# A change to a kernel

A Trainium2 kernel in raw Bass. Each change is traced through the code before it is run; then its result is given, and at the end why.

## The inputs

From the reference program:

~~~python
kernel_name = 'mk_seq_preln_d4_jaxref_r8_61da82'
~~~

The reference program's inputs, by name, type and shape:

~~~text
L0_attn_x: float32 [4, 512, 128]
L0_attn_Wq: float32 [128, 128]
L0_attn_Wk: float32 [128, 128]
L0_attn_Wv: float32 [256, 128]
L0_attn_Wg: float32 [256, 128]
L0_attn_Wgk1: float32 [32, 128]
L0_attn_Wgk2: float32 [128, 32]
L0_attn_bgk2: float32 [128]
L0_attn_Wout: float32 [128, 256]
L0_attn_rms_w: float32 [64]
L0_ffn_w_gate: float32 [16, 128]
L0_ffn_w1_e: float32 [16, 64, 128]
L0_ffn_w3_e: float32 [16, 64, 128]
L0_ffn_w2_e: float32 [16, 128, 64]
L0_ffn_w1_s: float32 [128, 128]
L0_ffn_w3_s: float32 [128, 128]
L0_ffn_w2_s: float32 [128, 128]
L1_attn_q_a: float32 [16, 128, 64]
L1_attn_q_b: float32 [16, 64, 8]
L1_attn_k_a: float32 [16, 128, 64]
L1_attn_k_b: float32 [16, 64, 8]
L1_attn_v_w: float32 [128, 128]
L1_attn_v_b: float32 [128]
L1_attn_o_w: float32 [128, 128]
L1_attn_o_b: float32 [128]
L1_ffn_up: float32 [8, 256, 128]
L1_ffn_gate: float32 [8, 256, 128]
L1_ffn_down: float32 [8, 128, 256]
L1_ffn_router: float32 [8, 128]
L1_ffn_w_up_s: float32 [256, 128]
L1_ffn_w_gate_s: float32 [256, 128]
L1_ffn_w_down_s: float32 [128, 256]
L2_attn_ln1_g: float32 [128]
L2_attn_ln1_b: float32 [128]
L2_attn_ln2_g: float32 [128]
L2_attn_ln2_b: float32 [128]
L2_attn_ca_sub_w: float32 [2, 384, 128]
L2_attn_ca_Wl_w: float32 [1, 2]
L2_attn_ca_W_w: float32 [384, 128]
L2_attn_ca_B_w: float32 [384, 128]
L2_attn_ca_sub_b: float32 [2, 384]
L2_attn_ca_Wl_b: float32 [1, 2]
L2_attn_ca_W_b: float32 [384]
L2_attn_ca_B_b: float32 [384]
L2_attn_cp_sub_w: float32 [2, 128, 128]
L2_attn_cp_Wl_w: float32 [1, 2]
L2_attn_cp_W_w: float32 [128, 128]
L2_attn_cp_B_w: float32 [128, 128]
L2_attn_cp_sub_b: float32 [2, 128]
L2_attn_cp_Wl_b: float32 [1, 2]
L2_attn_cp_W_b: float32 [128]
L2_attn_cp_B_b: float32 [128]
L2_attn_cf_sub_w: float32 [2, 512, 128]
L2_attn_cf_Wl_w: float32 [1, 2]
L2_attn_cf_W_w: float32 [512, 128]
L2_attn_cf_B_w: float32 [512, 128]
L2_attn_cf_sub_b: float32 [2, 512]
L2_attn_cf_Wl_b: float32 [1, 2]
L2_attn_cf_W_b: float32 [512]
L2_attn_cf_B_b: float32 [512]
L2_attn_cm_sub_w: float32 [2, 128, 512]
L2_attn_cm_Wl_w: float32 [1, 2]
L2_attn_cm_W_w: float32 [128, 512]
L2_attn_cm_B_w: float32 [128, 512]
L2_attn_cm_sub_b: float32 [2, 128]
L2_attn_cm_Wl_b: float32 [1, 2]
L2_attn_cm_W_b: float32 [128]
L2_attn_cm_B_b: float32 [128]
L2_ffn_w1_w: float32 [512, 128]
L2_ffn_w1_s: float32 [512]
L2_ffn_w2_w: float32 [512, 128]
L2_ffn_w2_s: float32 [512]
L2_ffn_h1_w: float32 [512, 512]
L2_ffn_h1_s: float32 [512]
L2_ffn_h2_w: float32 [512, 512]
L2_ffn_h2_s: float32 [512]
L2_ffn_w3_w: float32 [128, 512]
L2_ffn_w3_s: float32 [128]
L3_attn_Wq: float32 [1024, 128]
L3_attn_bq: float32 [1024]
L3_attn_Wk: float32 [1024, 128]
L3_attn_bk: float32 [1024]
L3_attn_Wv: float32 [1024, 128]
L3_attn_bv: float32 [1024]
L3_attn_Wo: float32 [128, 1024]
L3_attn_bo: float32 [128]
L3_ffn_wg: float32 [128, 8]
L3_ffn_w1: float32 [8, 128, 512]
L3_ffn_b1: float32 [8, 512]
L3_ffn_w2: float32 [8, 512, 128]
L3_ffn_b2: float32 [8, 128]
~~~

## The kernel

This version passes the check below. Parts that the changes do not touch are left out, as marked.

~~~python
from contextlib import ExitStack
import concourse.bass as bass
from concourse import mybir
import numpy as np
STAGES = (0, 1, 2, 3, 4, 5, 6, 7)
ALU = mybir.AluOpType
ACT = mybir.ActivationFunctionType
AX = mybir.AxisListType
F32 = mybir.dt.float32
F32R = mybir.dt.float32r
BF16 = mybir.dt.bfloat16
U32 = mybir.dt.uint32
P = 128
B, S, D = 4, 512, 128
TPC = S // P
# ... lines 16 to 32 left out
    def wait(self, n=None):
# ... lines 34 to 39 left out
class Shared:
    def __init__(self, nc, ctx, weights, extra):
# ... lines 42 to 47 left out
        self.sems, self.old_sems, self.fresh, self.stale = ExitStack(), ExitStack(), [], []
# ... lines 49 to 60 left out
    def stage_over(self):
        self.old_sems.close()
        self.old_sems, self.sems = self.sems, ExitStack()
# ... lines 64 to 71 left out
    def spare(self, ctx, name, stage, n):
# ... lines 73 to 78 left out
        return ctx.enter_context(self.nc.sbuf_tensor(name, [P, n], F32))[:, :]
# ... lines 80 to 97 left out
    def __init__(self, sh, ctx, tag, ps=None, src=None, keep=None, affine=None, split=False):
# ... lines 99 to 103 left out
        self.sh, self.ps, self.keep, self.affine = sh, ps, keep, affine
# ... lines 105 to 203 left out
class SplitWeights:
    def __init__(self, sh, ctx, tag, pieces):
        self.nc, self.tag, self.pieces, self.parts = sh.nc, tag, pieces, []
        for n, piece in enumerate(pieces):
            self.parts.append([ctx.enter_context(sh.nc.sbuf_tensor(f"{tag}_w{n}_{m}", [P, piece.shape[1]], F32R))
                               for m in ("hi", "lo")])
        self.s_hi, self.s_lo = sh.sem(f"{tag}_w_hi_ready"), sh.sem(f"{tag}_w_lo_ready")
    def scalar(self, which=None):
        for n in which or range(len(self.pieces)):
            self.nc.scalar.copy(self.parts[n][0][:, :], self.pieces[n]).then_inc(self.s_hi, 1)
# ... lines 214 to 218 left out
def ranks(nc, st, rank, s, before, gt, eq, parts=(0, 1, 2)):
# ... lines 220 to 242 left out
def gated_linear_attention(sh, stage, heads=4, dk=32, dv=64, rank=32, gate_norm=32.0, rms_eps=1e-5):
# ... lines 244 to 249 left out
    with ExitStack() as ctx:
        sb = lambda m, shape, dt=F32: ctx.enter_context(nc.sbuf_tensor(f"{tag}_{m}", shape, dt))
        sem = lambda m: sh.sem(f"{tag}_{m}")
        bank = lambda m, n=1: ctx.enter_context(nc.psum_tensor(f"{tag}_{m}", [P, n, S], F32))
# ... lines 254 to 275 left out
        turn = sb("wait_carrier", [P, 1])
# ... lines 277 to 290 left out
        s_y, s_x = sem("y_ready"), sem("x_updated")
# ... lines 292 to 322 left out
        part = lambda k: slice(k * TPC * heads // 2, (k + 1) * TPC * heads // 2)
# ... lines 324 to 335 left out
        block = ctx.enter_context(nc.Block())
        @block.sync
        def _(sp):
            sh.load_next(sp, stage)
            for c in range(B):
                if c < 2:
                    sp.wait_ge(s_cleared, c + 1)
                sp.wait_ge(s_qk, 2 * c + 1)
                for h in range(heads):
                    rows = slice(h * dk, (h + 1) * dk)
                    sp.dma_start(qx[rows, c % 2, h, :], qT[rows, c % 2, :]).then_inc(s_qx[c % 2], 16)
# ... lines 347 to 407 left out
        def _(pe):
# ... lines 409 to 524 left out
            def project_out(c):
# ... lines 526 to 532 left out
                last.then_inc(s_y, 1)
# ... lines 534 to 539 left out
            def project_half(k):
# ... lines 541 to 547 left out
                last.then_inc(s_y, 1)
# ... lines 549 to 581 left out
        def _(act):
# ... lines 583 to 651 left out
            def turned_o(c):
                act.wait_ge(s_ogT, c + 1)
                if c:
                    act.wait_ge(s_y, c)
                for k in range(2):
                    nc.scalar.copy(ogT[:, k, :], ps_o[:, k, :]).then_inc(s_ogTs, 1)
            def turned_half(k):
                act.wait_ge(s_ogT, B + k)
                if k == 0:
                    act.wait_ge(s_y, B - 1)
# ... lines 662 to 704 left out
        def _(dve):
# ... lines 706 to 722 left out
            def gate_input(c):
                dve.wait_ge(s_zp, c + 1)
                nc.vector.tensor_tensor(by_chunk(z[:, :]), by_chunk(odd_bank("z", c)),
                                        w["bgk2"].unsqueeze(1).broadcast_to([P, TPC, P]), ADD).then_inc(s_z, 1)
# ... lines 727 to 827 left out
            def gated(c):
# ... lines 829 to 831 left out
                nc.vector.tensor_tensor(by_head(og[:, :, :]),
                                        ps_o[:, :, :].rearrange("p k (i h e) -> p (k i h) e", h=heads, e=dv),
                                        rrms[:, :].unsqueeze(2).broadcast_to([P, TPC * heads, dv]), MUL).then_inc(s_on, 1)
# ... lines 835 to 837 left out
            def residual(c):
                dve.wait_ge(s_y, c + 1)
                nc.vector.tensor_tensor(sh.x[:, tiles(c), :], sh.x[:, tiles(c), :],
                                        odd_bank("y", c).rearrange("p (t d) -> p t d", t=TPC), ADD).then_inc(s_x, 1)
# ... lines 842 to 859 left out
            def residual_half(k):
                dve.wait_ge(s_y, B + k)
                ts = slice((B - 1) * TPC + k * TPC // 2, (B - 1) * TPC + (k + 1) * TPC // 2)
                nc.vector.tensor_tensor(sh.x[:, ts, :], sh.x[:, ts, :],
                                        odd_bank("y", B - 1, k).rearrange("p (t d) -> p t d", t=TPC)[:, two(k), :],
                                        ADD).then_inc(s_x, 1)
# ... lines 866 to 920 left out
def route_groups(nc, st, part, s, comb, before, gt, eq, small, groups=4, top_groups=2, top=4):
# ... lines 922 to 947 left out
    if part in (2, 3, 4):
# ... lines 949 to 958 left out
def routed_ffn(sh, stage, n_exp, f_exp, f_shared, score_func, route, part_steps):
# ... lines 960 to 965 left out
    K, LAG, DEEP = 3 * n_exp, 3, 4
    with ExitStack() as ctx:
        sb = lambda n, shape, dt=F32: ctx.enter_context(nc.sbuf_tensor(f"{tag}_{n}", shape, dt))
        sem = lambda n: sh.sem(f"{tag}_{n}")
        bank = lambda n, shape=(P, S), dt=F32: ctx.enter_context(nc.psum_tensor(f"{tag}_{n}", list(shape), dt))
# ... lines 971 to 974 left out
        ps_route = bank("route")
# ... lines 976 to 983 left out
        hidden = sb("hidden", [P, DEEP, S])
# ... lines 985 to 988 left out
        parts = parts_wide[:, :, 0:K].rearrange("p t (a e) -> p t a e", a=3)
# ... lines 990 to 995 left out
        before = sb("before", [P, n_exp, n_exp], BF16)
# ... lines 997 to 1003 left out
        s_gated, s_hidden = sem("gated_done"), sem("hidden_ready")
        s_hi, s_lo = sem("hidden_hi_ready"), sem("hidden_lo_ready")
        s_down, s_yT, s_turned, s_x = sem("down_done"), sem("yT_copied"), sem("y_turned"), sem("x_updated")
        block = ctx.enter_context(nc.Block())
# ... lines 1008 to 1013 left out
        def _(sp):
            sh.load_next(sp, stage)
        @block.gpsimd
        def _(pool):
            nc.gpsimd.memset(pick[:, :], 0.0).then_inc(s_pick, 1)
            for part in range(3):
                pool.wait_ge(s_pick, part + 1)
                nc.gpsimd.affine_select(out=pick[:, :], in_=pick[:, :], compare_op=ALU.not_equal, fill=1.0,
                                        base=-part * n_exp, pattern=[[-1, n_exp]],
                                        channel_multiplier=1).then_inc(s_pick, 1)
            make_before(nc, pool, before, n_exp, s_before)
            ln.rstd_of(pool, 0)
            split.gpsimd(pool, range(2))
            ln.rstd_of(pool, 1)
            ln.rstd_of(pool, 2)
            split.gpsimd(pool, range(2, 3))
            ln.rstd_of(pool, 3)
            split.gpsimd(pool, range(3, 6))
            for n in range(total):
                if n % UPP == 0 and n < units - 2 * UPP:
                    block_no = n // UPP + 2
                    split.gpsimd(pool, range(3 * block_no, 3 * block_no + 3))
                pool.wait_ge(s_hi, n + 1)
                nc.gpsimd.tensor_tensor(hid_lo[:, n % DEEP, :], hidden[:, n % DEEP, :],
                                        hid_hi[:, n % DEEP, :].bitcast(F32), ALU.subtract).then_inc(s_lo, 1)
        @block.tensor
        def _(pe):
# ... lines 1041 to 1048 left out
            def gate_up(n):
                c, u = divmod(n, units)
                if n >= 2:
                    pe.wait_ge(s_hidden, n - 1)
# ... lines 1053 to 1072 left out
            def turn_parts(c):
# ... lines 1074 to 1076 left out
                if c >= 2:
                    pe.wait_ge(s_x, c - 1)
# ... lines 1079 to 1081 left out
            def down(n):
                c, u = divmod(n, units)
                pe.wait_ge(s_lo, n + 1)
                if n == 0:
                    pe.wait_ge(ln.ready, B)
                if u == 0 and c >= 1:
                    pe.wait_ge(s_yT, c)
                us = slice(u % UPP * P, (u % UPP + 1) * P)
                if c == 0 and u % UPP == 0:
                    pe.wait_ge(split.s_lo, u // UPP * 3 + 3)
                w_hi, w_lo = split.parts[u // UPP * 3 + 2]
                nc.tensor.matmul(ps_yT[:, :], w_hi[:, us], hid_hi[:, n % DEEP, :], start=(u == 0), stop=False)
                nc.tensor.matmul(ps_yT[:, :], w_lo[:, us], hid_hi[:, n % DEEP, :], start=False, stop=False)
                nc.tensor.matmul(ps_yT[:, :], w_hi[:, us], hid_lo[:, n % DEEP, :], start=False,
                                 stop=(u == units - 1)).then_inc(s_down, 1)
# ... lines 1097 to 1122 left out
        def _(act):
# ... lines 1124 to 1134 left out
            def high(n):
                act.wait_ge(s_hidden, n + 1)
                if n >= DEEP:
                    act.wait_ge(s_down, n - DEEP + 1)
                nc.scalar.copy(hid_hi[:, n % DEEP, :], hidden[:, n % DEEP, :]).then_inc(s_hi, 1)
            def take_y(c):
                act.wait_ge(s_down, (c + 1) * units)
# ... lines 1142 to 1161 left out
        def _(dve):
# ... lines 1163 to 1171 left out
            def update(c):
                dve.wait_ge(s_turned, c + 1)
                nc.vector.tensor_tensor(sh.x[:, tiles(c), :], sh.x[:, tiles(c), :],
                                        ps_route[:, :].rearrange("p (t d) -> p t d", t=TPC), ALU.add).then_inc(s_x, 1)
# ... lines 1176 to 1181 left out
            nc.vector.tensor_copy(sel[:, :, :].rearrange("p u f -> p (u f)").rearrange("p (e f) -> p e f", e=n_exp),
                                  pick[:, :].unsqueeze(2).broadcast_to([P, n_exp, f_exp])).then_inc(s_sel, 1)
# ... lines 1184 to 1192 left out
            for n in range(total):
# ... lines 1194 to 1197 left out
                if u < n_shared:
                    nc.vector.tensor_tensor(hidden[:, n % DEEP, :], silu[:, n % 2, :], ps_up[n % 2][:, :],
                                            ALU.mult).then_inc(s_hidden, 1)
                else:
# ... lines 1202 to 1204 left out
                    nc.vector.tensor_tensor(hidden[:, n % DEEP, :], gated[:, n % 2, :], ps_comb[n % 2][:, :],
                                            ALU.mult).then_inc(s_hidden, 1)
# ... lines 1207 to 1216 left out
def ternary_ffn(sh, stage, hid=512):
    nc, w, tag = sh.nc, sh.w(stage), f"s{stage}"
    n = hid // P
    with ExitStack() as ctx:
        sb = lambda m, shape, dt=F32: ctx.enter_context(nc.sbuf_tensor(f"{tag}_{m}", shape, dt))
        sem = lambda m: sh.sem(f"{tag}_{m}")
        bank = lambda m, shape=(P, S): ctx.enter_context(nc.psum_tensor(f"{tag}_{m}", list(shape), F32))
        ps_a = [bank(f"a{i}") for i in range(2)]
        ps_b = [bank(f"b{i}") for i in range(2)]
        ps_y = [bank(f"y{i}", (P, TPC, D)) for i in range(2)]
        ps_t = [bank(f"t{i}") for i in range(2)]
# ... lines 1228 to 1240 left out
        s_y, s_x = sem("y_summed"), sem("x_updated")
# ... lines 1242 to 1246 left out
        block = ctx.enter_context(nc.Block())
        @block.sync
        def _(sp):
            sh.load_next(sp, stage)
            if clear:
                sp.wait_ge(s_empty, 3)
                sp.dma_start(sh.disp[0:SLOTS7].rearrange("(p r) d -> p r d", p=P), empty[:, :, :]).then_inc(
                    sh.slots_cleared, 16)
                sp.dma_start(sh.outs[0:2 * T].rearrange("(p r) d -> p r d", p=P), empty[:, :, 0:D]).then_inc(
                    sh.slots_cleared, 16)
                sp.wait_ge(sh.slots_cleared, 32)
        @block.gpsimd
        def _(pool):
            ln.rstd_of(pool, 0)
            split.gpsimd(pool, range(2 + n))
            for c in range(B):
                if c == 2 and clear:
                    nc.gpsimd.iota(empty_i[:, :], pattern=[[1, SLOTS7 // P]], base=T,
                                   channel_multiplier=SLOTS7 // P).then_inc(s_empty, 1)
                    nc.gpsimd.memset(empty[:, :, 0:D], 0.0).then_inc(s_empty, 1)
                    pool.wait_ge(s_empty, 2)
                    nc.gpsimd.tensor_copy(empty[:, :, D], empty_i[:, :]).then_inc(s_empty, 1)
                if c + 1 < B:
                    ln.rstd_of(pool, c + 1)
                for i, h in enumerate((h0, h1)):
                    if c == 0 and i == 1:
                        split.gpsimd(pool, range(2 + n, 2 + 2 * n))
                    for k in range(n):
                        pool.wait_ge(s_hi[i], c * n + k + 1)
                        nc.gpsimd.tensor_tensor(lo[i][:, k, :], h[:, k, :], hi[i][:, k, :].bitcast(F32),
                                                ALU.subtract).then_inc(s_lo[i], 1)
        @block.tensor
        def _(pe):
            pe.sem_inc(s_p1, 1)
            pe.sem_inc(s_y, 1)
# ... lines 1282 to 1284 left out
            for c in range(B):
# ... lines 1286 to 1321 left out
                pe.wait_ge(s_x, 1 + c)
# ... lines 1323 to 1328 left out
                last.then_inc(s_y, 1)
        @block.scalar
        def _(act):
            act.wait_ge(sh.wsem[stage], 16)
            split.scalar(range(2))
            ln.copied(act, 0)
            split.scalar(range(2, 2 + n))
            for c in range(B):
                for f in range(n):
                    act.wait_ge(s_up, c * n + f + 1)
                    nc.scalar.activation(silu[:, f % 2, :], ps_a[f % 2][:, :], ACT.Silu,
                                         scale=w["w1_s"][:, f:f + 1]).then_inc(s_silu, 1)
                if c + 1 < B:
                    ln.copied(act, c + 1)
                if c == 0:
                    split.scalar(range(2 + n, 2 + 2 * n))
                for s_sum, first, ps, out, scale, s_out in ((s_p1, 1, ps_a, h1, w["h1_s"], s_h1),
                                                            (s_p2, 0, ps_b, h2, w["h2_s"], s_h2)):
                    for f in range(n):
                        act.wait_ge(s_sum, first + c * n + f + 1)
                        if s_out is s_h2 and f == 0:
                            act.wait_ge(s_y, 1 + c)
                        nc.scalar.activation(out[:, f, :], ps[f % 2][:, :], ACT.Gelu,
                                             scale=scale[:, f:f + 1]).then_inc(s_out, 1)
        @block.vector
        def _(dve):
            dve.sem_inc(s_h0, 1)
            dve.sem_inc(s_x, 1)
# ... lines 1357 to 1366 left out
            for c in range(B):
# ... lines 1368 to 1385 left out
                dve.wait_ge(s_y, 1 + c + 1)
                nc.vector.tensor_tensor(sh.x[:, tiles(c), :], sh.x[:, tiles(c), :], ps_y[0][:, :, :],
                                        ALU.add).then_inc(s_x, 1)
QUADS = H8 // 4
# ... lines 1390 to 1420 left out
        for name, lag, part in TEMPLATE:
# ... lines 1422 to 1431 left out
def causal_attention(sh, stage, ctx, ln, probs, p1, p2, po, pm, wst, qk_bias, s_wst, wv, wo, v_bias, o_bias, scale,
# ... lines 1433 to 1458 left out
    s_oT, s_oTs, s_y, s_x = sem("o_transposed"), sem("oT_in_sbuf"), sem("y_ready"), sem("x_updated")
# ... lines 1460 to 1463 left out
    block = ctx.enter_context(nc.Block())
# ... lines 1465 to 1470 left out
    def _(sp):
        if extra:
            sp.dma_start(extra[0], extra[1]).then_inc(extra[2], 16)
        sh.load_next(sp, stage)
    @block.gpsimd
    def _(pool):
# ... lines 1477 to 1490 left out
        for c in range(B):
            ts = slice(c * TPC, (c + 1) * TPC)
            nc.gpsimd.tensor_tensor(resid[:, ts, :], resid[:, ts, :],
                                    o_bias.unsqueeze(1).broadcast_to([P, TPC, D]), ALU.add).then_inc(s_bias, 1)
# ... lines 1495 to 1511 left out
        if hs is not None:
            for c in range(B):
                ts = slice(c * TPC, (c + 1) * TPC)
                pool.wait_ge(s_x, c + 1)
                nc.gpsimd.tensor_tensor(sh.x[:, ts, :], sh.x[:, ts, :], hs[:, ts, :], ALU.add)
    @block.tensor
    def _(pe):
# ... lines 1519 to 1587 left out
        def turn(q):
            pe.wait_ge(s_oq, q + 1)
            for i in range(TPC):
                last = nc.tensor.transpose(po[:, i * P:(i + 1) * P], oq[:, i * P:(i + 1) * P], sh.ident[:, :])
            last.then_inc(s_turn, 1)
# ... lines 1593 to 1598 left out
        def project_out(item):
# ... lines 1600 to 1602 left out
            last.then_inc(s_y, 1)
# ... lines 1604 to 1624 left out
    def _(act):
        before_scalar(act)
        act.wait_ge(s_setup, SETUP)
        for item in plan:
            if item[0] in ("q", "k"):
                q, k = item[1], "qk".index(item[0])
                g = q % QUADS
                act.wait_ge(s_proj, 2 * q + k + 1)
                if q:
                    act.wait_ge(s_stack, 2 * (q - 1) + k + 1)
                nc.scalar.activation(low[:, k, :], pm[:, :], ACT.Identity, bias=low_bias[:, k, g:g + 1],
                                     scale=sel[:, k:k + 1]).then_inc(s_low, 1)
            elif item[0] == "exp_done":
                _, q, r = item
                n = EXPS * q + r
                act.wait_ge(s_sc, n + 1)
                if r == 0 and q >= 2:
                    act.wait_ge(s_pv, q - 1)
                if r < 4:
                    nc.scalar.activation(probs[:, q % 2, r, :], p2[n % 2][:, :], ACT.Exp, scale=scale).then_inc(s_exp, 1)
                else:
                    half = slice((r - 4) * S, (r - 3) * S)
                    nc.scalar.activation(probs[:, q % 2, 4, half].rearrange("p (b n) -> p b n", b=2),
                                         p2[n % 2][:, :].rearrange("p (b n) -> p b n", b=2)[:, :, 0:2 * P],
                                         ACT.Exp, scale=scale).then_inc(s_exp, 1)
            elif item[0] == "pv_done":
                act.wait_ge(s_pv, item[1] + 1)
                nc.scalar.copy(oq[:, :], po[:, :]).then_inc(s_oq, 1)
            elif item[0] == "oT_done":
                act.wait_ge(s_oT, item[1] + 1)
                nc.scalar.copy(oT, pm[:, :]).then_inc(s_oTs, 1)
    @block.vector
    def _(dve):
# ... lines 1658 to 1670 left out
        else:
            st.did(nc.vector.tensor_copy(bias[:, 0, :], qk_bias[:, 0:QUADS]))
            st.then(nc.vector.tensor_tensor(bias[:, 1, :], qk_bias[:, QUADS:2 * QUADS],
                                            one[:, :].broadcast_to([P, QUADS]), ALU.add))
# ... lines 1675 to 1681 left out
        for item in plan:
# ... lines 1683 to 1689 left out
            elif item[0] == "v_done":
# ... lines 1691 to 1694 left out
                nc.vector.tensor_tensor(v32[:, c % 2, :, :, 0:HD8],
                                        pm[:, :].rearrange("p (i h d) -> p i h d", i=TPC, h=H8),
                                        v_bias.rearrange("p (h d) -> p h d", h=H8).unsqueeze(1).broadcast_to(
# ... lines 1698 to 1716 left out
            elif item[0] == "norm":
# ... lines 1718 to 1725 left out
                nc.vector.tensor_tensor(
                    o[:, :, 32 * g:32 * g + 32].rearrange("p t (x d) -> p t x d", x=4), quad[:, :, :, 0:HD8],
                    recip[:, :, :].unsqueeze(3).broadcast_to([P, TPC, 4, HD8]), ALU.mult).then_inc(s_norm, 1)
            elif item[0] == "y_done":
                d = item[1]
                dve.wait_ge(s_y, d + 1)
                dve.wait_ge(s_bias, d + 1)
                ts = slice(d * TPC, (d + 1) * TPC)
                nc.vector.tensor_tensor(resid[:, ts, :], resid[:, ts, :],
                                        pm[:, :].rearrange("p (t d) -> p t d", t=TPC), ALU.add).then_inc(s_x, 1)
def low_rank_attention(sh, stage):
    nc, w, tag = sh.nc, sh.w(stage), f"s{stage}"
    R = 64
    with ExitStack() as ctx:
        bank = lambda m, shape=(P, S): ctx.enter_context(nc.psum_tensor(f"{tag}_{m}", list(shape), F32))
# ... lines 1741 to 1748 left out
        def factors_tensor(pe):
            for k in range(2):
                rows = slice(k * R, (k + 1) * R)
# ... lines 1752 to 1757 left out
        def factors_scalar(act):
            act.wait_ge(s_zero, 2)
            for k in range(2):
                act.wait_ge(s_prod, k + 1)
                nc.scalar.copy(wst[0][:, k, :, 0:3, :], p2[k][:, 0:D].rearrange("p (h d) -> p h d", h=H8).unsqueeze(
                    2).broadcast_to([P, H8, 3, HD8])).then_inc(s_whi, 1)
            ln.scalar(act)
        def weights_vector(dve):
            ln.vector(dve)
            dve.wait_ge(sh.wsem[stage], 16)
            for k in range(2):
                dve.wait_ge(s_whi, k + 1)
                nc.vector.tensor_tensor(wst[1][:, k, :, 0:3, :],
                                        p2[k][:, 0:D].rearrange("p (h d) -> p h d", h=H8).unsqueeze(2).broadcast_to(
# ... lines 1772 to 1785 left out
def generated_attention(sh, stage):
    nc, w, tag = sh.nc, sh.w(stage), f"s{stage}"
    width = sum(n for _, n in L2_SEGMENTS)
    with ExitStack() as ctx:
        bank = lambda m, shape=(P, S): ctx.enter_context(nc.psum_tensor(f"{tag}_{m}", list(shape), F32))
# ... lines 1791 to 1806 left out
        def three_times(k):
            return gen["ca_w"][:, k * D:(k + 1) * D].rearrange("p (h d) -> p h d", h=H8).unsqueeze(
                2).broadcast_to([P, H8, 3, HD8])
# ... lines 1810 to 1822 left out
        def tanh_scalar(act):
# ... lines 1824 to 1826 left out
            for k, (name, m) in enumerate(L2_SEGMENTS):
                for i, sub in enumerate((w["sub0"], sub1)):
# ... lines 1829 to 1856 left out
def generated_mlp(sh, stage, hid=512):
# ... lines 1858 to 1860 left out
    with ExitStack() as ctx:
        sb = lambda m, shape, dt=F32: ctx.enter_context(nc.sbuf_tensor(f"{tag}_{m}", shape, dt))
        sem = lambda m: sh.sem(f"{tag}_{m}")
        bank = lambda m, shape=(P, S): ctx.enter_context(nc.psum_tensor(f"{tag}_{m}", list(shape), F32))
        ps_h = [bank(f"h{i}") for i in range(4)]
        ps_y = [bank(f"y{i}", (P, TPC, D)) for i in range(2)]
        ps_t = [bank(f"t{i}") for i in range(2)]
        ln = LayerNorm(sh, ctx, tag, ps_t, src=sh.hs, affine=(w["ln2_g"], w["ln2_b"]))
        h = sb("h", [P, 4, S])
        s_h, s_gelu, s_y, s_x, s_bias = (sem("h_summed"), sem("h_ready"), sem("y_summed"), sem("x_updated"),
                                         sem("bias_added"))
        block = ctx.enter_context(nc.Block())
        @block.gpsimd
        def _(pool):
            for c in range(B):
                ln.rstd_of(pool, c)
            for c in range(B):
                pool.wait_ge(ln.s_xn, (c + 1) * TPC)
                ts = slice(c * TPC, (c + 1) * TPC)
                nc.gpsimd.tensor_tensor(sh.x[:, ts, :], sh.x[:, ts, :],
                                        gen["cm_b"].unsqueeze(1).broadcast_to([P, TPC, D]), ALU.add).then_inc(s_bias, 1)
        @block.tensor
        def _(pe):
            pe.sem_inc(s_y, 1)
            ln.turned(pe, 0)
            for c in range(B):
                pe.wait_ge(ln.ready, c + 1)
                for f in range(n):
                    pe.wait_ge(s_gelu, 1 + c * n + f)
                    nc.tensor.matmul(ps_h[f][:, :], gen["cf_w"][:, f * P:(f + 1) * P], sh.xnT[:, cols(c)],
                                     start=True, stop=True).then_inc(s_h, 1)
                if c + 1 < B:
                    ln.turned(pe, c + 1)
                pe.wait_ge(s_x, 1 + c)
                for k in range(n):
                    pe.wait_ge(s_gelu, 4 + c * n + k + 1)
                    for i in range(TPC):
                        last = nc.tensor.matmul(ps_y[0][:, i, :], h[:, k, i * P:(i + 1) * P],
                                                gen["cm_w"][:, k * D:(k + 1) * D], start=(k == 0 and i == 0),
                                                stop=(k == n - 1), skip_group_check=True)
                last.then_inc(s_y, 1)
        @block.scalar
        def _(act):
            act.sem_inc(s_gelu, 4)
            ln.copied(act, 0)
            for c in range(B):
                for f in range(n):
                    act.wait_ge(s_h, c * n + f + 1)
                    if f == 0:
                        act.wait_ge(s_y, 1 + c)
                    nc.scalar.activation(h[:, f, :], ps_h[f][:, :], ACT.Gelu_apprx_tanh,
                                         bias=gen["cf_b"][:, f:f + 1]).then_inc(s_gelu, 1)
                    if f == 1 and c + 1 < B:
                        ln.copied(act, c + 1)
        @block.vector
        def _(dve):
            dve.sem_inc(s_x, 1)
            ln.stats_of(dve, 0)
            for c in range(B):
                if c + 1 < B:
                    ln.stats_of(dve, c + 1)
                ln.scaled(dve, c)
            for c in range(B):
                dve.wait_ge(s_bias, c + 1)
                dve.wait_ge(s_y, 1 + c + 1)
                nc.vector.tensor_tensor(sh.x[:, tiles(c), :], sh.x[:, tiles(c), :], ps_y[0][:, :, :],
                                        ALU.add).then_inc(s_x, 1)
# ... lines 1928 to 1930 left out
        sh.hs = ctx.enter_context(nc.sbuf_tensor("hs", [P, NT, D], F32))
# ... lines 1932 to 1957 left out
def full_attention(sh, stage, heads=16, dh=64):
# ... lines 1959 to 1962 left out
    with ExitStack() as ctx:
        sb = lambda m, shape, dt=F32: ctx.enter_context(nc.sbuf_tensor(f"{tag}_{m}", shape, dt))
        sem = lambda m: sh.sem(f"{tag}_{m}")
        bank = lambda m, n=1: ctx.enter_context(nc.psum_tensor(f"{tag}_{m}", [P, n, S], F32))
        pj = [bank(f"odd_jobs{i}")[:, 0, :] for i in range(2)]
        p1, p2 = bank("for_max", 2), bank("scores", 2)
        both = bank("pv_and_sums", 2)
# ... lines 1970 to 1996 left out
        s_y, s_x, s_bias = sem("y_summed"), sem("x_updated"), sem("o_bias_added")
# ... lines 1998 to 2000 left out
        fills = {item: k for k, item in enumerate(odd)}
        chunks = [(m, half) for half in range(2) for m in WEIGHTS]
        split_at = {chunk: k + 1 for k, chunk in enumerate(chunks)}
        block = ctx.enter_context(nc.Block())
        def emptied(item):
# ... lines 2006 to 2014 left out
            return s_x, TPC * item[1] + item[2] + 1
        def max_bank(g, j):
            return both if g == 0 and j % 2 else p1
        def split_product(out, stationary, moving):
            for part, (a, b) in enumerate(((0, 0), (1, 0), (0, 1))):
# ... lines 2020 to 2022 left out
        def _(sp):
            sh.load_next(sp, stage)
        @block.gpsimd
        def _(pool):
            def add_bias(c):
                pool.wait_ge(ln.s_xn, (c + 1) * TPC)
                pool.wait_ge(s_bo, 1)
                ts = slice(c * TPC, (c + 1) * TPC)
                nc.gpsimd.tensor_tensor(sh.x[:, ts, :], sh.x[:, ts, :],
                                        bo[:, :].unsqueeze(1).broadcast_to([P, TPC, D]), ALU.add).then_inc(s_bias, 1)
            def low_weights(k):
                m, half = chunks[k]
                at = slice(half * S, (half + 1) * S)
# ... lines 2036 to 2065 left out
        def _(pe):
            pe.wait_ge(sh.wsem[stage], 16)
            for k in range(PAIRS):
                last = nc.tensor.matmul(po[:, 0:D], w["bv"][:, k:k + 1].broadcast_to([P, P]),
# ... lines 2070 to 2076 left out
            for item in plan:
# ... lines 2078 to 2080 left out
                elif what == "proj":
# ... lines 2082 to 2084 left out
                    m, at = WEIGHTS[k], slice(n * P, (n + 1) * P)
# ... lines 2086 to 2089 left out
                elif what == "v":
# ... lines 2091 to 2095 left out
                    rows, at = slice(i * P, (i + 1) * P), slice(half * S, (half + 1) * S)
                    split_product(ps, (x_hi[:, c % 2, rows], x_lo[:, c % 2, rows]),
                                  (w_hi["wv"][:, at], w_lo["wv"][:, at])).then_inc(s_v, 1)
                elif what == "max":
# ... lines 2100 to 2106 left out
                    for x in range(2):
                        rows = slice(x * dh, (x + 1) * dh)
# ... lines 2109 to 2117 left out
                elif what == "sc":
                    _, g, j = item
                    at, slot = slice(j * P, (j + 1) * P), g % SLOTS
# ... lines 2121 to 2126 left out
                    for part in range(4):
                        for x in range(2):
                            rows = slice(x * dh, (x + 1) * dh)
# ... lines 2130 to 2162 left out
                elif what == "out":
# ... lines 2164 to 2169 left out
                    last.then_inc(s_y, 1)
        @block.scalar
        def _(act):
            act.wait_ge(sh.wsem[stage], 16)
            for m, half in chunks:
                at = slice(half * S, (half + 1) * S)
# ... lines 2176 to 2212 left out
        def _(dve):
            for item in plan:
# ... lines 2215 to 2222 left out
                elif what == "scaled":
# ... lines 2224 to 2227 left out
                    if item[1] == 0:
# ... lines 2229 to 2231 left out
                        nc.vector.tensor_copy(pick[:, :], any_of[:, :].broadcast_to([P, P])).then_inc(s_const, 1)
# ... lines 2233 to 2252 left out
                elif what == "recip":
                    _, g, j = item
                    at = slice(j * P, (j + 1) * P)
# ... lines 2256 to 2259 left out
                elif what == "norm":
# ... lines 2261 to 2264 left out
                    if c and n == 0:
                        dve.wait_ge(s_y, TPC * c)
                    nc.vector.tensor_tensor(oT[:, n, :], po, recip[:, :], ALU.mult).then_inc(s_norm, 1)
                elif what == "out":
                    _, c, i = item
                    t = c * TPC + i
                    dve.wait_ge(s_y, t + 1)
                    dve.wait_ge(s_bias, c + 1)
                    nc.vector.tensor_tensor(sh.x[:, t, :], sh.x[:, t, :], pj[fills[item] % 2][:, 0:D],
                                            ALU.add).then_inc(s_x, 1)
def dispatched_ffn(sh, stage, n_exp=8, hid=512, top=2):
    nc, w, tag = sh.nc, sh.w(stage), f"s{stage}"
    cap = top * (-(-T // n_exp))
    slots = n_exp * cap
    U = top * NT
    n_up, n_slot = hid // P, cap // P
    assert cap == S
    GROUP, K16 = 4, top * n_exp
    with ExitStack() as ctx:
        sb = lambda m, shape, dt=F32: ctx.enter_context(nc.sbuf_tensor(f"{tag}_{m}", shape, dt))
        sem = lambda m: sh.sem(f"{tag}_{m}")
        bank = lambda m: ctx.enter_context(nc.psum_tensor(f"{tag}_{m}", [P, S], F32))
        ps_t = [bank(f"turned{i}") for i in range(2)]
        ps_up = [bank(f"up{i}") for i in range(2)]
        ps_y = [bank(f"y{i}") for i in range(2)]
        ps_route, ps_count = [bank("route"), ps_up[0]], [bank("count"), ps_up[1]]
        ROW = D + 1
        disp, outs = sh.disp, sh.outs
        assert slots == SLOTS7
        xn = sb("xn", [P, NT, ROW])
        ln = LayerNorm(sh, ctx, tag, ps_t, keep=xn[:, :, 0:D])
        token_i = sb("token_int", [P, NT], mybir.dt.int32)
        slot_i = sb("slot_int", [P, n_slot], mybir.dt.int32)
        slot = sb("slot", [P, n_slot])
        slot_first = sb("first_slots", [P, n_exp])
        second = sb("second_choice", [P, n_exp, n_slot])
        place = sb("place", [P, 2, n_slot])
        place_i = sb("place_int", [P, 2, n_slot], U32)
        tri = sb("tri", [P, P], BF16)
        ones = sb("ones", [P, P], BF16)
        before = sb("before", [P, n_exp, n_exp])
# ... lines 2306 to 2313 left out
        chosen = sb("chosen", [P, NT, top, n_exp], BF16)
        slot_of = sb("slot_in_expert", [P, NT, top, n_exp])
        run = sb("counts_so_far", [P, top, n_exp])
        limit = sb("slot_limit", [P, n_exp])
        kept, picked = sb("kept", [P, NT, n_exp]), sb("picked", [P, NT, n_exp])
        weighted = sb("weighted", [P, NT, top, n_exp])
# ... lines 2320 to 2324 left out
        rows = sb("rows", [P, 3, n_slot, ROW])
        rowsT = sb("rowsT", [P, 2, S])
        hidden = sb("hidden", [P, 2, n_up, S])
        y = sb("y", [P, 2, n_slot, D])
        back = sb("back", [P, U, D])
        w1, w2 = sb("w1", [P, n_exp * hid]), sb("w2", [P, n_exp * hid])
        b2 = sb("b2", [P, n_exp * D])
# ... lines 2332 to 2339 left out
        s_up, s_hidden, s_down, s_y = sem("up_done"), sem("hidden_ready"), sem("down_done"), sem("y_ready")
        s_out, s_x = [sem(f"y_stored{i}") for i in range(2)], sem("x_steps")
        s_back = [sem(f"rows_back{i}") for i in range(U // GROUP)]
        groups = [k * B + c for c in range(B) for k in range(top)]
        block = ctx.enter_context(nc.Block())
        @block.sync
        def _(sp):
            sh.load_next(sp, stage)
            n = n_exp * hid
            sp.dma_start(w1[:, :], sh.extra[stage][:, 0:n]).then_inc(s_w1, 16)
            sp.dma_start(w2[:, :], sh.extra[stage][:, n:2 * n]).then_inc(s_w2, 16)
            sp.dma_start(b2[:, :], sh.extra[stage][:, 2 * n:]).then_inc(s_w2, 16)
            sp.wait_ge(s_put, 16 * U)
            for e in range(n_exp):
                if e >= 3:
                    sp.wait_ge(s_turn, e - 2)
                    sp.wait_ge(s_placed, e - 2)
                sp.dma_start(rows[:, e % 3, :, :], disp[e * cap:(e + 1) * cap].rearrange(
                    "(t p) d -> p t d", p=P)).then_inc(s_rows[e % 3], 16)
            for half in s_out:
                sp.wait_ge(half, 16 * n_slot * n_exp // 2)
            for g in groups:
# ... lines 2362 to 2367 stand in the diff
            nc.gpsimd.memset(ones[:, :], 1.0).then_inc(s_const, 1)
            nc.gpsimd.memset(tri[:, :], 1.0).then_inc(s_const, 1)
            nc.gpsimd.memset(run[:, 1, :], 0.0).then_inc(s_const, 1)
            nc.gpsimd.iota(spare_i[:, :], pattern=[[P, U]], base=slots, channel_multiplier=1).then_inc(s_const, 1)
            nc.gpsimd.iota(token_i[:, :], pattern=[[P, NT]], base=0, channel_multiplier=1).then_inc(s_number, 1)
            nc.gpsimd.iota(slot_i[:, :], pattern=[[P, n_slot]], base=0, channel_multiplier=1).then_inc(s_number, 1)
            ln.rstd_of(pool, 1)
            make_before(nc, pool, before, n_exp, s_before)
            pool.wait_ge(s_const, 4)
# ... lines 2377 to 2381 left out
                nc.gpsimd.indirect_dma_start(disp, bass.IndirectOffsetOnAxis(ap=idx[:, u:u + 1], axis=0),
                                             xn[:, u % NT, :], None).then_inc(s_put, 16)
            pool.wait_ge(sh.slots_cleared, 32)
            for c in range(B):
                pool.wait_ge(s_idx, c + 1)
                for t in range(c * TPC, (c + 1) * TPC):
                    put(t)
            pool.wait_ge(s_second, 1)
            for t in range(NT):
# ... lines 2391 to 2398 stand in the diff
        def _(pe):
            pe.wait_ge(sh.wsem[stage], 16)
            def route(c):
                logits = ps_route[c % 2][:, 0:TPC * n_exp].rearrange("p (t e) -> p t e", t=TPC)
                pe.wait_ge(ln.ready, c + 1)
                if c >= 2:
                    pe.wait_ge(s_less, c - 1)
                for i, t in enumerate(range(c * TPC, (c + 1) * TPC)):
                    last = nc.tensor.matmul(logits[:, i, :], sh.xnT[:, t * P:(t + 1) * P], w["wg"],
                                            start=True, stop=True)
                last.then_inc(s_logits, 1)
            def count(c):
# ... lines 2411 to 2415 left out
                ps, n = ps_count[c % 2], TPC * K16
# ... lines 2417 to 2432 left out
            def turn(e):
                pe.wait_ge(s_rows[e % 3], 16 * (e // 3 + 1))
                if e >= 2:
                    pe.wait_ge(s_rowsT, e - 1)
                for i in range(n_slot):
                    last = nc.tensor.transpose(ps_t[e % 2][:, i * P:(i + 1) * P], rows[:, e % 3, i, 0:D], sh.ident[:, :])
                last.then_inc(s_turn, 1)
            def up(e):
                pe.wait_ge(s_rowsT, e + 1)
                for f in range(n_up):
                    m = e * n_up + f
                    if m >= 2:
                        pe.wait_ge(s_hidden, m - 1)
                    nc.tensor.matmul(ps_up[m % 2][:, :], w1[:, m * P:(m + 1) * P], rowsT[:, e % 2, :],
                                     start=True, stop=True).then_inc(s_up, 1)
            def down(e):
                pe.wait_ge(s_hidden, (e + 1) * n_up)
                if e >= 2:
                    pe.wait_ge(s_y, e - 1)
                for i in range(n_slot):
                    for f in range(n_up):
                        m = e * n_up + f
# ... lines 2455 to 2470 stand in the diff
            act.wait_ge(sh.wsem[stage], 16)
            for c in range(B):
                ln.copied(act, c)
                act.wait_ge(s_less, c + 1)
                mine = probs[:, c * TPC:(c + 1) * TPC, :]
                nc.scalar.activation(mine, mine, ACT.Exp).then_inc(s_exp, 1)
            for e in range(n_exp):
                act.wait_ge(s_turn, e + 1)
                if e >= 2:
                    act.wait_ge(s_up, (e - 1) * n_up)
                nc.scalar.copy(rowsT[:, e % 2, :], ps_t[e % 2][:, :]).then_inc(s_rowsT, 1)
                for f in range(n_up):
                    m = e * n_up + f
                    act.wait_ge(s_up, m + 1)
                    if e >= 2 and f == 0:
                        act.wait_ge(s_down, e - 1)
                    nc.scalar.activation(hidden[:, e % 2, f, :], ps_up[m % 2][:, :], ACT.Relu,
                                         bias=w["b1"][:, m:m + 1]).then_inc(s_hidden, 1)
        @block.vector
        def _(dve):
            st = Steps(dve, s_route, 0, ROUTE_DISPATCH_STEPS)
            wide = lambda a: a.unsqueeze(2).broadcast_to([P, a.shape[1], n_exp])
            every = lambda a, n: a.unsqueeze(1).broadcast_to([P, n] + list(a.shape[1:]))
            def less_max(c):
                dve.wait_ge(s_logits, c + 1)
                ts = slice(c * TPC, (c + 1) * TPC)
                logits = ps_route[c % 2][:, 0:TPC * n_exp].rearrange("p (t e) -> p t e", t=TPC)
                st.then(nc.vector.tensor_reduce(stat[:, ts], logits, AX.X, ALU.max))
                nc.vector.tensor_tensor(probs[:, ts, :], logits, wide(stat[:, ts]), ALU.subtract).then_inc(s_less, 1)
            def choose(c):
                ts = slice(c * TPC, (c + 1) * TPC)
# ... lines 2502 to 2509 left out
                for k in range(top):
# ... lines 2511 to 2513 left out
            def keep(ts, k):
                n = ts.stop - ts.start
                us = slice(k * NT + ts.start, k * NT + ts.stop)
# ... lines 2517 to 2525 left out
            def give_slots(c):
                ts = slice(c * TPC, (c + 1) * TPC)
                dve.wait_ge(s_count, c + 1)
                within = ps_count[c % 2][:, 0:TPC * K16].rearrange("p (t k e) -> p t k e", t=TPC, k=top)
                st.then(nc.vector.tensor_tensor(slot_of[:, ts, :, :], within, every(run[:, :, :], TPC), ALU.add))
                st.did(nc.vector.tensor_tensor(run[:, :, :], run[:, :, :], ps_count[c % 2][:, TPC * K16:(TPC + 1) * K16].rearrange(
                    "p (k e) -> p k e", k=top), ALU.add))
# ... lines 2533 to 2562 left out
            keep(slice(0, NT), 1).then_inc(s_second, 1)
            dve.wait_ge(s_second, 1)
            by_choice = lambda a: a.rearrange("p (k t) -> p t k", k=top)
            st.then(nc.vector.tensor_tensor(weighted[:, :, :, :], chosen[:, :, :, :],
                                            probs[:, :, :].unsqueeze(2).broadcast_to([P, NT, top, n_exp]), ALU.mult))
# ... lines 2568 to 2570 left out
            for k in range(top):
# ... lines 2572 to 2577 left out
            at = Steps(dve, s_place, 0, 2 + n_exp)
            n_first = slot_first[:, :].unsqueeze(2).broadcast_to([P, n_exp, n_slot])
            at.then(nc.vector.tensor_tensor(second[:, :, :], slot[:, :].unsqueeze(1).broadcast_to([P, n_exp, n_slot]),
                                            n_first, ALU.is_ge))
            at.then(nc.vector.tensor_scalar(second[:, :, :], second[:, :, :], float(T), None, ALU.mult))
            dve.wait_ge(s_w2, 32)
            for e in range(n_exp):
                dve.wait_ge(s_rows[e % 3], 16 * (e // 3 + 1))
                if e >= 2:
# ... lines 2587 to 2596 stand in the diff
                    dve.wait_ge(s_back[u // GROUP], 16)
                if u >= NT:
                    dve.wait_ge(s_x, n - GROUP + 1)
                nc.vector.scalar_tensor_tensor(out=sh.x[:, u % NT, :], in0=back[:, u, :], scalar=gate[:, u:u + 1],
                                               in1=sh.x[:, u % NT, :], op0=ALU.mult, op1=ALU.add).then_inc(s_x, 1)
ROUTE_DISPATCH_STEPS = 96
def program(nc, x_in, weights, extra, out):
    with ExitStack() as ctx:
        sh = Shared(nc, ctx, weights, extra)
        sem = lambda n: ctx.enter_context(nc.semaphore(n))
        s_x, s_zero, s_id, s_half, s_out = (sem("x_loaded"), sem("ident_cleared"), sem("ident_made"),
                                            sem("mhalf_made"), sem("x_stored"))
        with nc.Block() as block:
            @block.sync
            def _(sp):
                for c in range(B):
                    sp.dma_start(sh.x[:, c * TPC:(c + 1) * TPC, :],
                                 x_in[c].rearrange("(t p) d -> p t d", p=P)).then_inc(s_x, 16)
                sh.load_weights(sp, list(weights)[0])
                sp.wait_ge(s_x, 16 * B)
            @block.gpsimd
            def _(pool):
                nc.gpsimd.memset(sh.mhalf[:, :], -0.5).then_inc(s_half, 1)
                for n, m in enumerate((sh.ident, sh.identb)):
                    nc.gpsimd.memset(m[:, :], 0.0).then_inc(s_zero, 1)
# ... lines 2622 to 2638 stand in the diff
    3: lambda sh, s: routed_ffn(sh, s, 8, 256, 256, ACT.Copy, route_top1, ROUTE_TOP1_STEPS),
    2: low_rank_attention,
    4: generated_block,
    5: ternary_ffn,
    6: full_attention,
    7: dispatched_ffn,
}
def _t(a):
    import numpy as np
# ... lines 2648 to 2653 left out
def _stacked(v):
    import numpy as np
    parts = np.zeros((2, QUADS, 4, 4, HD8), v.dtype)
    parts[:, :, :, 0:3, :] = v.reshape(2, QUADS, 4, 1, HD8)
    return parts.reshape(2 * QUADS, P).T
def _rows(v):
    import numpy as np
    return np.broadcast_to(v.reshape(1, -1), (P, v.size))
def _layout(stage, a):
    import numpy as np
    cat = lambda *parts: np.concatenate(parts, axis=1)
# ... lines 2665 to 2668 left out
    if stage == 1:
        down = cat(_fold(_t(a["w2_s"])), _fold(a["w2_e"].transpose(0, 2, 1).reshape(-1, D)))
        return [("router", _t(a["w_gate"])), ("gate", cat(_t(a["w1_s"]), _t(a["w1_e"]))),
                ("up", cat(_t(a["w3_s"]), _t(a["w3_e"]))), ("down", down)]
# ... lines 2673 to 2677 left out
    if stage == 3:
        down = cat(_fold(_t(a["w_down_s"])), _fold(a["down"].transpose(0, 2, 1).reshape(-1, D)))
        return [("router", _t(a["router"])), ("gate", cat(_t(a["w_gate_s"]), _t(a["gate"]))),
                ("up", cat(_t(a["w_up_s"]), _t(a["up"]))), ("down", down)]
# ... lines 2682 to 2701 left out
    if stage == 7:
        down = a["w2"].reshape(8, 4, P, D).transpose(2, 0, 1, 3).reshape(P, -1)
        return [("wg", a["wg"]), ("b1", a["b1"].reshape(-1, P).T),
                ("extra", cat(a["w1"].transpose(1, 0, 2).reshape(D, -1), down, _rows(a["b2"])))]
    if stage == 5:
        return [("w1", _t(a["w1_w"])), ("w2", _t(a["w2_w"])), ("h1", _fold(_t(a["h1_w"]))),
# ... lines 2708 to 2711 left out
def kernel(**inputs):
# ... lines 2713 to 2719 left out
    for stage in STAGES:
        mine = {k[len(_NAMES[stage]) + 1:]: np.asarray(v) for k, v in inputs.items()
                if k.startswith(_NAMES[stage] + "_")}
        parts = _layout(stage, mine)
        if parts[-1][0] == "extra":
            late = np.ascontiguousarray(parts.pop()[1])
            arrays[f"extra{stage}"] = late
            extra[stage] = nc.dram_tensor(f"extra{stage}", list(late.shape), F32, kind="ExternalInput").ap()
        packed = np.zeros((P, sum(v.shape[1] for _, v in parts)), np.float32)
        at, table = 0, []
        for name, v in parts:
# ... lines 2731 to 2738 left out
~~~

## The check

Each version is built for the chip and then run in the instruction-level simulator with its race detector on. The run must end, and the outputs must be finite and agree with the reference within bounds. A version can fail by a data race, a semaphore race, a deadlock, NaN or inf, wrong values, a read of memory that it has not written, or a refusal by the build. The simulator fills memory that was never written with NaN and refuses most reads of bytes that still belong to an earlier tile.

## Change 1, to the kernel above

~~~diff
--- before.py
+++ after.py
@@ -2362,6 +2362,11 @@
                 at = g * GROUP
                 sp.dma_start(back[:, at:at + GROUP, :], outs[at * P:(at + GROUP) * P].rearrange(
                     "(t p) d -> p t d", p=P)).then_inc(s_back[g], 16)
+            for c in range(B):
+                sp.wait_ge(s_x, top * TPC * (c + 1))
+                sp.dma_start(sh.out[c].rearrange("(t p) d -> p t d", p=P),
+                             sh.x[:, c * TPC:(c + 1) * TPC, :]).then_inc(sh.s_out, 16)
+            sp.wait_ge(sh.s_out, 16 * B)
         @block.gpsimd
         def _(pool):
             ln.rstd_of(pool, 0)
@@ -2391,8 +2396,8 @@
                 put(NT + t)
             for e in range(n_exp):
                 pool.wait_ge(s_placed, e + 1)
-                pool.wait_ge(s_y, e + 1)
                 for i in range(n_slot):
+                    pool.wait_ge(s_y, e + 1 + (i if e == n_exp - 1 else 0))
                     nc.gpsimd.indirect_dma_start(outs, bass.IndirectOffsetOnAxis(ap=place_i[:, e % 2, i:i + 1], axis=0),
                                                  y[:, e % 2, i, :], None).then_inc(s_out[e % 2], 16)
         @block.tensor
@@ -2455,16 +2460,18 @@
                         last = nc.tensor.matmul(ps_y[e % 2][:, i * P:(i + 1) * P], hidden[:, e % 2, f, i * P:(i + 1) * P],
                                                 w2[:, m * D:(m + 1) * D], start=(f == 0 and i == 0),
                                                 stop=(f == n_up - 1), skip_group_check=True)
-                last.then_inc(s_down, 1)
+                    if e == n_exp - 1 or i == n_slot - 1:
+                        last.then_inc(s_down, 1)
             turn(0)
             pe.wait_ge(s_w1, 16)
             pe.wait_ge(s_w2, 32)
-            for e in range(n_exp):
+            for e in range(n_exp - 1):
                 up(e)
-                if e + 1 < n_exp:
-                    turn(e + 1)
+                turn(e + 1)
                 if e >= 1:
                     down(e - 1)
+            down(n_exp - 2)
+            up(n_exp - 1)
             down(n_exp - 1)
         @block.scalar
         def _(act):
@@ -2587,10 +2594,13 @@
                     dve.wait_ge(s_out[e % 2], 16 * n_slot * (e // 2))
                 at.then(nc.vector.tensor_tensor(place[:, e % 2, :], rows[:, e % 3, :, D], second[:, e, :], ALU.add))
                 nc.vector.tensor_copy(place_i[:, e % 2, :], place[:, e % 2, :]).then_inc(s_placed, 1)
-                dve.wait_ge(s_down, e + 1)
-                nc.vector.tensor_tensor(y[:, e % 2, :, :], ps_y[e % 2][:, :].rearrange("p (t d) -> p t d", t=n_slot),
-                                        b2[:, e * D:(e + 1) * D].unsqueeze(1).broadcast_to([P, n_slot, D]),
-                                        ALU.add).then_inc(s_y, 1)
+                parts = [slice(i, i + 1) for i in range(n_slot)] if e == n_exp - 1 else [slice(0, n_slot)]
+                for i, part in enumerate(parts):
+                    dve.wait_ge(s_down, e + 1 + i)
+                    nc.vector.tensor_tensor(y[:, e % 2, part, :],
+                                            ps_y[e % 2][:, :].rearrange("p (t d) -> p t d", t=n_slot)[:, part, :],
+                                            b2[:, e * D:(e + 1) * D].unsqueeze(1).broadcast_to(
+                                                [P, part.stop - part.start, D]), ALU.add).then_inc(s_y, 1)
             at.end()
             for n, u in enumerate(g * GROUP + i for g in groups for i in range(GROUP)):
                 if u % GROUP == 0:
@@ -2622,17 +2632,10 @@
                     pool.wait_ge(s_zero, n + 1)
                     nc.gpsimd.affine_select(out=m[:, :], in_=m[:, :], compare_op=ALU.not_equal, fill=1.0,
                                             base=0, pattern=[[-1, P]], channel_multiplier=1).then_inc(s_id, 1)
+        sh.out, sh.s_out = out, s_out
         for stage in weights:
             RUN[stage](sh, stage)
             sh.stage_over()
-        with nc.Block() as block:
-            @block.sync
-            def _(sp):
-                for c in range(B):
-                    sp.dma_start(out[c].rearrange("(t p) d -> p t d", p=P),
-                                 sh.x[:, c * TPC:(c + 1) * TPC, :]).then_inc(s_out, 16)
-                sp.wait_ge(s_out, 16 * B)
-        sh.old_sems.close()
 RUN = {
     0: gated_linear_attention,
     1: lambda sh, s: routed_ffn(sh, s, 16, 64, 128, ACT.Sigmoid, route_groups, ROUTE_GROUPS_STEPS),
~~~

### Trace

1. The hunks, in the diff's order.
 - SP, stage 7: four new stores from `sh.x` to `sh.out[c]`, each behind `s_x`, counted on `sh.s_out`.
 - Pool: the `s_y` wait moves inside the `i` loop, and its target grows by `i` for the last expert. It touches `y[:, e % 2, i, :]`.
 - PE `down(e)`: `then_inc(s_down, 1)` moves into the `i` loop, for every `i` when `e == n_exp - 1`, else only for the last `i`. The bank is `ps_y[e % 2]`.
 - PE main order: the loop stops at `n_exp - 1`, followed by `down(6)`, `up(7)`, `down(7)`.
 - DVE: the evacuation of `ps_y[e % 2]` into `y` is cut into four pieces for the last expert, each with a wait on `s_down` and an increment of `s_y`.
 - `program`: `sh.out, sh.s_out` are set; the final Block and `sh.old_sems.close()` go.

2. Numbers. T is 4*512 = 2048, NT 16, TPC 4, `cap` 2*256 = 512, `n_slot` 4, `n_up` 4, U 32, GROUP 4, `n_exp` 8. The list `groups` is 0, 4, 1, 5, 2, 6, 3, 7.

3. New stores. Does `s_x >= top * TPC * (c + 1)` cover chunk c? The targets are 8, 16, 24 and 32. The DVE loop adds one per instruction: n = 0..3 uses group 0 (u 0..3, tiles 0..3), and n = 4..7 uses group 4 (u 16..19, tiles 0..3 again). At 8 both choices for tiles 0..3 are added. A middle trip, c = 2, has n = 16..23, groups 2 and 6, tiles 8..11, target 24. The last is n = 31, target 32. Later DVE instructions write other tiles. The increments ride on the DVE instructions themselves, and the Trainium skill's PSUM page describes VectorE's queue as strict FIFO. `sh.out[c]` has the shape and rearrangement that the removed Block used. The four stores share `sh.s_out`, but the only wait is for the full 64, so no partial count is trusted. This hunk holds.

4. Names. `sh.out` and `sh.s_out` are set before the `for stage in weights` loop, so stage 7 finds them. The local list `s_out` of `dispatched_ffn` is a different object. STAGES ends in 7, so no later stage changes `sh.x`.

5. Removed block. Its waits were only `s_out >= 64`, which SP now makes inside stage 7. The removed close released semaphores after the last stage; nothing printed allocates afterwards. Lines 64 to 71 are left out, so nothing more is drawn from this.

6. PE order. Can `down(6)` before `up(7)` stall? `down(6)` needs `s_hidden >= 28` and `s_y >= 5`. ACT at e = 6 needs `s_turn >= 7`, `s_up` up to 28 and `s_down >= 5`; `up(6)` and `down(0)`..`down(4)` all precede. DVE reaches `s_y = 5` after `down(4)`. Then `up(7)` needs `s_rowsT >= 8`: ACT copies at e = 7 after `s_turn >= 8` (`turn(7)` ran at loop trip 6) and `s_up >= 24`. Its `s_hidden` targets run 27, 28, 29, 30, and ACT's first Relu of e = 7 needs `s_down >= 6`, which `down(5)` gave. `down(7)` needs `s_hidden >= 32` and `s_y >= 6`. No cycle appears.

7. Counts on `s_down`. For e = 0..6 only i = 3 increments, giving 1..7. For e = 7 the values are 8, 9, 10, 11. DVE waits `e + 1 + i`: 1 for e = 0, 4 for e = 3, and 8, 9, 10, 11 for e = 7. ACT's targets reach 6 only. They agree, with one incrementer.

8. Counts on `s_y`. DVE gives 1..7, then 8..11. Pool waits `e + 1` for e < 7 and 8 + i at e = 7, each before reading `y[:, 1, i, :]`, the piece DVE has just written. PE's targets are at most 6. DVE's overwrite of `y[:, 1]` at e = 7 is behind `s_out[1] >= 64 * 3 = 192`, the scatters of e = 1, 3, 5. SP's later wait of `16 * 4 * 4 = 256` per half still covers every scatter.

9. Operands of the split. `y[:, 1, i:i+1, :]`, the PSUM view sliced likewise and the bias broadcast to [P, 1, 128] have matching shapes, with one PSUM input and fp32 throughout. They are legal for DVE.

10. Bank use at e = 7. Is anything keeping PE out of the bank while DVE reads a piece? `ps_y = [bank(f"y{i}") for i in range(2)]`, each [128, 512] fp32, is 2048 bytes per partition, one whole bank. All four `i` groups of expert 7 go to `ps_y[1][:, i * P:(i + 1) * P]`: byte ranges 0..511, 512..1023, 1024..1535 and 1536..2047 of the same bank, on all 128 partitions.

11. By hand: PE waits once, on `s_hidden >= 32` and `s_y >= 6`, then issues 16 matmuls. After the fourth, `s_down` becomes 8. DVE, waiting for `e + 1 + 0 = 8`, starts reading columns 0..127. PE has no wait between i = 0 and i = 1, so matmuls five to eight write columns 128..255 of that bank meanwhile. At `s_down` 9 the second read meets the i = 2 matmuls, and at 10 the third meets i = 3. Only the fourth read, at 11, finds PE finished with the bank.

12. Do disjoint columns save it? The addresses never overlap, and the values would be right: only i = 0, f = 0 carries `start`, so later groups find clear bits and overwrite first. But the Trainium skill's PSUM page says that TensorE writing while VectorE reads the same bank and quadrant raises a collision error, disjoint columns included, with no stall. Before the change, the sole increment came after the sixteenth matmul, which kept the two engines apart. The printed `residual_half` passes `k` to `odd_bank("y", B - 1, k)`, so that half-wise evacuation names its bank by half. Here there is no second bank.

13. Can DVE be late enough to miss the overlap? It could be if earlier DVE work for e = 7 (`place`, `place_i`, waits on `s_rows` and `s_out[1]`) held it until PE finished. Those depend on the scatters of e = 5, so the overlap is a matter of timing, but no semaphore orders the read after matmuls 5 to 16.

14. Weighing. Stores, counts, order and shapes all close. One fault is left: DVE reads of `ps_y[1]` at `s_down` 8, 9 and 10 are unordered against PE writes into the same bank. It depends on no input value and precedes any output store. The forecast is a PSUM bank conflict; what remains for a pass is a check that orders accesses by bytes alone, or DVE arriving late.

Verdict before the run: it fails with a data race (chance of passing: 22 in 100).

### Result

The version failed with a data race.

~~~text
PsumBankConflict: PSUM bank conflict (core 0): DVE READ(s7_y1) and the earlier PE WRITE(s7_y1) both use PSUM bank 5, partitions 0-31, and nothing orders them: the earlier instruction is PE instruction #7142 and engine DVE is only synchronized with PE instructions through #7132.
Prior Instruction I-19544 :  PE Matmult out=[dt.float32@s7_y1_set+384:[[512, 128], [1, 128]]] in=[dt.float32@s7_w2_set+3712:[[4096, 128], [1, 128]], dt.float32@s7_hidden_set+2944:[[4096, 128], [1, 128]]] start_tensor_calc=False stop_tensor_calc=False tile_size=(128, 128) tile_position=(0, 0) 
Current Instruction I-20014 : DVE TensorTensor wait:S[s7_down_done]>=8 out=[dt.float32@s7_y_set+512:[[1024, 128], [1, 128]]] in=[dt.float32@s7_y1_set:[[512, 128], [1, 128]], dt.float32@s7_b2_set+896:[[1024, 128], [1, 128]]] op=AluOpType.add  update:S[s7_y_ready]++1
~~~

## Trying a fix

Steps 10 and 11 found this. #7132 is expert 7's fourth matmul, counted by `s7_down_done` 8; #7142, ten later, is i = 3, f = 1, at offset 384 of `s7_y1`. Each piece needs its own bank; `ps_t` and `ps_up` are drained by then.

~~~diff
--- before.py
+++ after.py
@@ -2289,4 +2289,6 @@
         ps_y = [bank(f"y{i}") for i in range(2)]
         ps_route, ps_count = [bank("route"), ps_up[0]], [bank("count"), ps_up[1]]
+        last_banks = [ps_y[(n_exp - 1) % 2], ps_t[0], ps_t[1], ps_up[0]]
+        y_bank = lambda e, i: last_banks[i] if e == n_exp - 1 else ps_y[e % 2]
         ROW = D + 1
         disp, outs = sh.disp, sh.outs
@@ -2458,6 +2460,7 @@
                     for f in range(n_up):
                         m = e * n_up + f
-                        last = nc.tensor.matmul(ps_y[e % 2][:, i * P:(i + 1) * P], hidden[:, e % 2, f, i * P:(i + 1) * P],
-                                                w2[:, m * D:(m + 1) * D], start=(f == 0 and i == 0),
+                        last = nc.tensor.matmul(y_bank(e, i)[:, i * P:(i + 1) * P], hidden[:, e % 2, f, i * P:(i + 1) * P],
+                                                w2[:, m * D:(m + 1) * D],
+                                                start=(f == 0 and (i == 0 or e == n_exp - 1)),
                                                 stop=(f == n_up - 1), skip_group_check=True)
                     if e == n_exp - 1 or i == n_slot - 1:
@@ -2599,5 +2602,5 @@
                     dve.wait_ge(s_down, e + 1 + i)
                     nc.vector.tensor_tensor(y[:, e % 2, part, :],
-                                            ps_y[e % 2][:, :].rearrange("p (t d) -> p t d", t=n_slot)[:, part, :],
+                                            y_bank(e, i)[:, :].rearrange("p (t d) -> p t d", t=n_slot)[:, part, :],
                                             b2[:, e * D:(e + 1) * D].unsqueeze(1).broadcast_to(
                                                 [P, part.stop - part.start, D]), ALU.add).then_inc(s_y, 1)
~~~

Each piece of expert 7 now has its own bank, and `start` clears that bank's bits. `up(7)` waits for `s_rowsT` 8, so ACT has drained `ps_t`; `down(7)` waits for `s_hidden` 32, so `ps_up` is drained too. No bank or count is added. The remaining risk is a fault in the new stores or in left-out lines that the conflict hid; that seems small. Chance of passing: 90 in 100.

The patched version passed the check.

The run confirms the patch, though not on a chip: it cures the fault, and each value of `s_down` from 8 to 11 now covers all of expert 7's writes to the bank read. Nothing of the change is given up, no wait is added, and the printed code shows no other place to mend. The stores, the matmul order and the removed Block passed together; no run tested them alone.

## Why change 1 failed

The rule is per bank and quadrant, not per byte: it comes from the message and from the Trainium skill's PSUM page. A chip would be harmed where the accesses overlap: that page measures a TensorE write against a VectorE read there as `PSUM_COLLISION`, with wrong data mostly read. This kernel on a chip: not run.

The trace in hindsight. The forecast was right, for the right cause. Steps 10 to 12 decided it.

One step is false. Step 13: "Those depend on the scatters of e = 5"; of the work listed, `place` and `place_i` follow `s_out[1] >= 192`, but the wait on `s_rows` does not depend on those scatters.

The result settles step 13's doubt about DVE arriving late and step 14's about a check by bytes alone: the checker orders by bank. The patched version keeps the new stores and the PE order, so its pass agrees with steps 3 to 6.

To carry over. When one evacuation of a PSUM tile is cut into pieces with a semaphore increment per piece, check whether TensorE still writes later pieces into the same bank and quadrant; disjoint columns do not separate the engines.
